# A change to a kernel

A Trainium2 kernel in raw Bass. Each change is traced through the code before it is run; then its result is given, and at the end why.

## The inputs

From the reference program:

~~~python
kernel_name = 'mk_gnn_ffn_d4_gnn_r16_3dbe13'
~~~

The reference program's inputs, by name, type and shape:

~~~text
x: float32 [3125, 256]
src: int32 [50000]
dst: int32 [50000]
edge_attr_3: float32 [50000, 3]
L0_gnn_W0: float32 [256, 256]
L0_gnn_b0: float32 [256]
L0_gnn_g0: float32 [256]
L0_gnn_beta0: float32 [256]
L0_gnn_W1: float32 [256, 256]
L0_gnn_b1: float32 [256]
L0_gnn_g1: float32 [256]
L0_gnn_beta1: float32 [256]
L0_ffn_gate_w: float32 [256, 8]
L0_ffn_gate_b: float32 [8]
L0_ffn_w1: float32 [8, 256, 1024]
L0_ffn_b1: float32 [8, 1024]
L0_ffn_w2: float32 [8, 1024, 256]
L0_ffn_b2: float32 [8, 256]
L1_gnn_W1: float32 [256, 512]
L1_gnn_b1: float32 [512]
L1_gnn_g1: float32 [512]
L1_gnn_be1: float32 [512]
L1_gnn_W2: float32 [512, 512]
L1_gnn_b2: float32 [512]
L1_gnn_g2: float32 [512]
L1_gnn_be2: float32 [512]
L1_gnn_W3: float32 [512, 256]
L1_gnn_b3: float32 [256]
L1_ffn_Wg: float32 [256, 8]
L1_ffn_bg: float32 [8]
L1_ffn_bias: float32 [8]
L1_ffn_W1: float32 [8, 256, 512]
L1_ffn_b1: float32 [8, 512]
L1_ffn_W2: float32 [8, 512, 256]
L1_ffn_b2: float32 [8, 256]
L2_gnn_W: float32 [256, 256]
L2_gnn_a_src: float32 [8, 32]
L2_gnn_a_dst: float32 [8, 32]
L2_gnn_edge_W: float32 [256, 3]
L2_gnn_edge_b: float32 [256]
L2_gnn_bias: float32 [256]
L2_ffn_Wr: float32 [256, 8]
L2_ffn_br: float32 [8]
L2_ffn_W1: float32 [8, 256, 256]
L2_ffn_b1: float32 [8, 256]
L2_ffn_g1: float32 [8, 256]
L2_ffn_be1: float32 [8, 256]
L2_ffn_m1: float32 [8, 256]
L2_ffn_v1: float32 [8, 256]
L2_ffn_W2: float32 [8, 256, 256]
L2_ffn_b2: float32 [8, 256]
L2_ffn_g2: float32 [8, 256]
L2_ffn_be2: float32 [8, 256]
L2_ffn_m2: float32 [8, 256]
L2_ffn_v2: float32 [8, 256]
L2_ffn_Wo: float32 [8, 256, 256]
L2_ffn_bo: float32 [8, 256]
L3_gnn_W: float32 [256, 256]
L3_gnn_att_src: float32 [4, 64]
L3_gnn_att_dst: float32 [4, 64]
L3_gnn_bias: float32 [256]
L3_ffn_Wg: float32 [256, 8]
L3_ffn_bg: float32 [8]
L3_ffn_W1: float32 [8, 256, 512]
L3_ffn_b1: float32 [8, 512]
L3_ffn_W2: float32 [8, 512, 256]
L3_ffn_b2: float32 [8, 256]
~~~

## The kernel

This version passes the check below. Parts that the changes do not touch are left out, as marked.

~~~python
import numpy as np
import concourse.bass as bass
from concourse import mybir
F32, I32, BF16 = mybir.dt.float32, mybir.dt.int32, mybir.dt.bfloat16
ALU, ACT, AX = mybir.AluOpType, mybir.ActivationFunctionType, mybir.AxisListType
ds = bass.ds
P = 128
NODES, D = 3125, 256
B = 125
NBLK = NODES // B
EDGES = 50000
EC = EDGES // B
SC = -(-EDGES // P)
HEAD = 48
EXP = 8
URS = {0: 512, 1: 256, 3: 256}
UNITS = {0: EXP, 1: (2 * NODES + EXP * (URS[1] - 1)) // URS[1], 3: (2 * NODES + EXP * (URS[3] - 1)) // URS[3]}
# ... lines 18 to 23 stand in the diff
NTMIN = EDGES // P + NBLK
NT = 416
EU = 8
EG = EU // 2
assert NTMIN <= NT and NT % EU == 0 and EC % EU == 0
PF = 8
RT = 16
NBANK = 8
BW = RT + RT // NBANK
BIG = float(2.0 ** 100)
XW = NBLK * D
# ... lines 35 to 37 left out
C_ID, C_IOTA, C_STRICT, C_UPTO, C_ONE, C_TILE, C_EPS = 0, 128, 256, 381, 506, 634, 1050
C_SPARE, C_STEP = 1054, 1079
C_ROW = C_STEP + max(STEPS.values())
C_BELOW = C_ROW + 1
# ... lines 42 to 57 left out
def col_at(name):
    at = 0
    for n, w in COLS:
        if n == name:
            return at
        at += w
# ... lines 64 to 66 left out
        self.eng, self.sem, self.n, self.i, self.per, self.k = eng, sem, 0, None, 0, 0
    def enter(self, i, per):
        self.i, self.per, self.k = i, per, 0
# ... lines 70 to 75 left out
    def link(self, ins):
        if self.i is None:
            self.n += 1
        else:
            self.k += 1
        ins.then_inc(self.sem, 1)
        self.eng.wait_ge(self.sem, self.value())
# ... lines 83 to 85 left out
class Mem:
# ... lines 87 to 91 left out
    def sb(self, name, shape, dtype):
        return self.nc.alloc_sbuf_tensor(self.name(name), shape, dtype)
    def psum(self, name):
        return self.nc.alloc_psum_tensor(self.name(name), [P, 512], F32)
    def sem(self, name):
        return self.nc.alloc_semaphore(self.name(name))
def build(nc, a, out, upto=99):
    m = Mem(nc)
    sb = m.sb
    m.X = sb("x_res", [B, XW], F32)
    m.bufa = sb("bufa", [P, BUFW], F32)
    m.bufb = sb("bufb", [P, BUFW], F32)
    m.cst = sb("cst", [P, C_END], F32)
    m.rows = sb("rows", [P, ROWN], F32)
    m.cols = sb("cols", [P, COLN], F32)
    m.lists = {k: sb(f"list_{k}", [P, NT * PF], F32) for k in ("src", "dst")}
    m.blk = {"dst": sb("blk_dst", [1, NT], I32)}
    m.banks = {k: sb(f"banks_{k}", [1, NT // RT * BW], I32) for k in ("src", "dst")}
    m.quads = sb("quads", [1, NT // EG * (EG + 1)], I32)
    m.ends = {k: sb(f"ends_{k}", [1, 32], I32) for k in ("src", "dst")}
    m.fresh = sb("fresh", [P, NT], F32)
    m.slots = sb("slots", [P, NT], I32)
    m.seg = sb("seg", [P, 64], F32)
# ... lines 115 to 132 stand in the diff
    load(nc, m)
    bin_slots(nc, m, "src", None)
    bin_slots(nc, m, "dst", "src")
    m.placed = m.moved = 0
    m.block_regs = {}
    X, XN, AGG = m.X, m.bufb[:B, 0:XW], m.bufa
    layernorm(nc, m, X[:], XN, meanwhile(m, 2))
    for l in range(2):
        store_table(nc, m, XN, m.table, D)
        aggregate(nc, m, "src", m.table, D, True, True, Arena(m.bufb[:, XW:]))
        sage_layer(nc, m, l, XN)
    residual(nc, m, XN)
    if upto >= 1:
        ffn(nc, m, 0, XN)
    if upto >= 2:
        layernorm(nc, m, X[:], XN, fetch_list(m))
        gcn(nc, m, XN)
    if upto >= 3:
        ffn(nc, m, 1, XN)
    if upto >= 4:
        gat(nc, m, 2, XN)
    if upto >= 5:
        ffn(nc, m, 2, XN)
    if upto >= 6:
        gat(nc, m, 3, XN)
    if upto >= 7:
        ffn(nc, m, 3, XN)
# ... lines 160 to 163 left out
            def _(sp):
                sp.dma_start(out.rearrange("(t p) w -> p t w", p=B),
                             m.X[:, :].rearrange("p (t w) -> p t w", w=D)).then_inc(stored, 16)
                sp.wait_ge(stored, 16)
def load(nc, m):
    with nc.cleanup_on_exit():
        loaded = m.sem("loaded")
        with nc.Block() as block:
            @block.sync
            def _(sp):
                sp.dma_start(m.cst[:, :], m.a["consts"]).then_inc(loaded, 16)
                sp.dma_start(m.rows[:, :], m.a["rows"]).then_inc(loaded, 16)
                sp.dma_start(m.cols[:, :], m.a["cols"]).then_inc(loaded, 16)
                sp.dma_start(m.X[:, :].rearrange("p (t w) -> p t w", w=D),
# ... lines 178 to 190 stand in the diff
    def also(block):
        r0 = m.placed
        m.placed = r0 + rounds
        sent = m.sem("sent")
        block.gpsimd(lambda pool: scatter_records(pool, m, "dst", r0 * EU, m.placed * EU, sent))
    return also
def fetch_list(m):
    def also(block):
        assert m.placed == EC // EU
        listed = m.sem("listed")
        @block.sync
        def _(sp):
            sp.dma_start(m.lists["dst"][:, :], m.ldram["dst"][0:P * NT, :].rearrange("(p c) f -> p (c f)", p=P)
                         ).then_inc(listed, 16)
            sp.wait_ge(listed, 16)
    return also
def move_records(m, tiles):
    def also(block):
# ... lines 209 to 212 left out
        def _(pool):
            for c in range(c0, c0 + tiles):
                pool.indirect_dma_start(
                    out=m.lsorted, out_offset=bass.IndirectOffsetOnAxis(ap=m.slots[:, c:c + 1], axis=0),
                    in_=m.lists["dst"][:, c * PF:(c + 1) * PF], in_offset=None).then_inc(moved, 16)
            pool.wait_ge(moved, 16 * tiles)
    return also
def bin_slots(nc, m, key, other_list):
    count_degree = key == "dst"
    rows, cols = (B, EC) if key == "dst" else (P, SC)
    inputs = ("dst", "src") if key == "dst" else ("by_src", "by_src_dst")
    with nc.cleanup_on_exit():
        sb, sem = m.sb, m.sem
        wa = m.bufa[:rows, :]
        names = ["key", "hi", "lo", "onehot", "scan", "tmp", "rank", "zero", "slot"]
        W = {n: wa[:, i * cols:(i + 1) * cols] for i, n in enumerate(names)}
        keyi = wa[:, 9 * cols:10 * cols].bitcast(I32)
        othi = wa[:, 10 * cols:11 * cols].bitcast(I32)
        iq = wa[:, 11 * cols:12 * cols].bitcast(I32)
        iq2 = wa[:, 12 * cols:13 * cols].bitcast(I32)
# ... lines 233 to 239 stand in the diff
        cnt, base, ti = cnt[:rows], base[:rows], ti[:rows]
        tii, none = small[:, 192:192 + NBLK].bitcast(I32), small[:, 224:224 + NBLK]
        ohl = sb("ohl", [B, 2, 5, B], BF16)
        ohh = sb("ohh", [B, 2, 5, NBLK], BF16)
        blkall = sb("blkall", [P, NT], F32)
        blkf = blkall[0:1, :]
        banki = wa[0:1, 17 * cols:17 * cols + NT].bitcast(I32)
# ... lines 247 to 249 left out
        edges_in, filled, steps, counted = sem("edges_in"), sem("filled"), sem("steps"), sem("counted")
# ... lines 251 to 254 left out
        zeros = m.bufb[:, 6750:6750 + CLEAR // P * D]
        sent, listed, slotted, packed = sem("sent"), sem("listed"), sem("slotted"), sem("packed")
        with nc.Block() as block:
            @block.sync
            def _(sp):
# ... lines 260 to 263 left out
                if clear_tokens:
                    sp.wait_ge(blank, 1)
                    for u in range(SPARE // CLEAR):
                        sp.dma_start(m.tokens[u * CLEAR:(u + 1) * CLEAR, :].rearrange("(t p) w -> p t w", p=P),
                                     zeros.rearrange("p (t w) -> p t w", w=D)).then_inc(tokens_clear, 16)
                sp.wait_ge(filled, 1)
                sp.dma_start(m.ldram[key][0:P * NT, :].rearrange("(p c) f -> p (c f)", p=P), fill).then_inc(prefilled, 16)
# ... lines 271 to 274 left out
                if clear_tokens:
                    sp.wait_ge(tokens_clear, 16 * (SPARE // CLEAR))
                if other_list:
                    sp.wait_ge(sent, 16 * (SC - HEAD))
                    sp.dma_start(m.lists[other_list][:, :],
                                 m.ldram[other_list][0:P * NT, :].rearrange("(p c) f -> p (c f)", p=P)
# ... lines 281 to 283 left out
            def _(pool):
                if other_list:
                    scatter_records(pool, m, other_list, HEAD, SC, sent)
                else:
                    pool.wait_ge(prefilled, 16)
                    pool.wait_ge(packed, 2)
                    pool.wait_ge(slotted, 1)
                    scatter_records(pool, m, key, 0, HEAD, sent)
            @block.tensor
            def _(pe):
# ... lines 294 to 297 left out
                if count_degree:
                    pe.matmul(pd[:B, 0:NBLK], m.cst[:B, C_ONE:C_ONE + B], W["zero"][:, 0:NBLK], start=True,
                              stop=True, skip_group_check=True)
                    with pe.Fori(0, EC // 10) as i:
# ... lines 302 to 308 left out
            def _(v):
                c = Chain(v, steps)
                link = c.link
                fv = fill.rearrange("p (c f) -> p c f", f=PF)
# ... lines 313 to 320 left out
                link(v.memset(pay, 0.0))
                v.wait_ge(edges_in, 48 if key == "dst" else 32)
                link(v.tensor_copy(W["key"], keyi))
                link(v.tensor_scalar(W["hi"], W["key"], float(B), None, ALU.is_ge))
                for b in range(2, NBLK if key == "dst" else NBLK + 1):
                    link(v.scalar_tensor_tensor(W["hi"], W["key"], float(B * b), W["hi"], ALU.is_ge, ALU.add))
                link(v.scalar_tensor_tensor(W["lo"], W["hi"], -float(B), W["key"], ALU.mult, ALU.add))
                with v.Fori(0, NBLK) as b:
# ... lines 329 to 332 left out
                    link(v.tensor_tensor(W["tmp"], W["onehot"], W["scan"], ALU.mult))
                    link(v.tensor_tensor(W["rank"], W["rank"], W["tmp"], ALU.add))
                c.leave(NBLK)
                v.tensor_scalar(tiles[:rows], cnt, 1.0, None, ALU.mult).then_inc(counted, 1)
                v.memset(none, 0.0)
                if key == "src":
                    v.tensor_copy(payv[:, :, 0].bitcast(I32), othi).then_inc(packed, 1)
                    v.tensor_copy(payv[:, :, 1], W["lo"]).then_inc(packed, 1)
                v.wait_ge(prefixed, 1)
                link(v.tensor_scalar(tot, ps[:, 32:32 + NBLK], 1.0, float(P - 1), ALU.max, ALU.add))
# ... lines 343 to 345 left out
                link(v.tensor_tensor_scan(tstart, tiles, none, 0.0, ALU.add, ALU.add))
                link(v.tensor_tensor(tstart, tstart, tiles, ALU.subtract))
                link(v.tensor_scalar(ti, tstart[:rows], float(P), -1.0, ALU.mult, ALU.add))
                link(v.tensor_tensor(base, ti, ps[:rows, 0:NBLK], ALU.add))
                with v.Fori(0, NBLK) as b:
                    c.enter(b, 2)
                    link(v.tensor_scalar(W["tmp"], W["hi"], iota[:, ds(b, 1)], base[:, ds(b, 1)], ALU.is_equal,
                                         ALU.mult))
                    link(v.tensor_tensor(W["slot"], W["slot"], W["tmp"], ALU.add))
# ... lines 355 to 359 left out
                link(v.tensor_copy(W["tmp"], iq))
                link(v.tensor_copy(W["scan"], iq2))
                link(v.scalar_tensor_tensor(W["slot"], W["tmp"], float(NT), W["scan"], ALU.mult, ALU.add))
                if key == "dst":
                    v.tensor_copy(slot_new, W["slot"])
                else:
                    spare = m.cst[:, C_TILE:C_TILE + SC]
                    link(v.tensor_scalar(W["tmp"], spare, float(P * NT), None, ALU.add))
                    link(v.scalar_tensor_tensor(W["tmp"], W["hi"], float(NBLK), W["tmp"], ALU.is_ge, ALU.mult))
                    link(v.tensor_tensor(W["slot"], W["slot"], W["tmp"], ALU.add))
                    v.tensor_copy(m.slots[:, 0:SC], W["slot"]).then_inc(slotted, 1)
                tile = m.cst[:, C_TILE:C_TILE + NT]
# ... lines 372 to 381 left out
                if key == "dst":
# ... lines 383 to 393 left out
                    link(v.tensor_tensor(small[0:1, 300:300 + NBLK], m.seg[0:1, 0:NBLK], m.seg[0:1, 32:32 + NBLK], ALU.add))
                    link(v.tensor_scalar(small[0:1, 300:300 + NBLK], small[0:1, 300:300 + NBLK], -1.0, None, ALU.add))
                    v.tensor_copy(m.bounds[:, 32:32 + NBLK], small[0:1, 300:300 + NBLK])
                v.memset(endf, float(NT))
# ... lines 398 to 406 left out
                if key == "dst":
                    v.tensor_copy(payv[:, :, 0].bitcast(I32), othi)
                    v.tensor_copy(payv[:, :, 1], W["lo"])
                    v.tensor_copy(payv[:, :, 2:5], attr.rearrange("p (c f) -> p c f", f=3))
                    link(v.memset(payv[:, :, 5:6], 1.0))
                if count_degree:
                    v.sem_inc(hot_used, 2)
                    with v.Fori(0, EC // 10) as i:
# ... lines 415 to 420 left out
                                last = v.tensor_scalar(ohh[:, g, q, :], iota, W["hi"][:, ds(col, 1)], None,
                                                       ALU.is_equal)
                            last.then_inc(hot, 1)
                    v.wait_ge(hot_used, 2 + EC // 5)
# ... lines 425 to 433 stand in the diff
        sem = m.sem
        st = m.small[:B, 0:6 * NBLK]
        f = st.rearrange("p (t s) -> p s t", s=6)
        mean, var, dif, std, inv, nb = [m.small[:B, 200 + 32 * i:200 + 32 * i + NBLK] for i in range(6)]
        steps, var_ready, std_ready = sem("steps"), sem("var_ready"), sem("std_ready")
        with nc.Block() as block:
# ... lines 440 to 442 left out
            def _(v):
                c = Chain(v, steps)
                link = c.link
                with v.Fori(0, NBLK // TU) as i:
                    c.enter(i, 1)
                    for k in range(TU):
                        ins = v.bn_stats(st[:, ds((i * TU + k) * 6, 6)], src[:, ds((i * TU + k) * D, D)])
# ... lines 450 to 461 left out
                with v.Fori(0, NBLK // TU) as i:
                    for k in range(TU):
                        t = i * TU + k
                        v.tensor_scalar(dst[:, ds(t * D, D)], src[:, ds(t * D, D)], inv[:, ds(t, 1)],
                                        nb[:, ds(t, 1)], ALU.mult, ALU.add)
            @block.scalar
            def _(act):
                act.wait_ge(var_ready, 1)
                act.activation(std, var, ACT.Sqrt, bias=m.cst[:B, C_EPS:C_EPS + 1]).then_inc(std_ready, 1)
def store_table(nc, m, src, table, width):
    with nc.cleanup_on_exit():
        stored = m.sem("stored")
        with nc.Block() as block:
            @block.sync
            def _(sp):
                sp.dma_start(table.rearrange("(t p) w -> p t w", p=B),
                             src.rearrange("p (t w) -> p t w", w=width)).then_inc(stored, 16)
                sp.wait_ge(stored, 16)
GROUPS = NT // EG
RING = 4
# ... lines 482 to 511 left out
class Arena:
    def __init__(self, view):
        self.view, self.at = view, 0
    def take(self, parts, shape, dtype=F32):
        n = int(np.prod(shape))
        cols = (n + 1) // 2 if dtype == BF16 else n
        v = self.view[:parts, self.at:self.at + cols]
        self.at += cols
        assert self.at <= self.view.shape[1]
        if dtype == BF16:
            v = v.bitcast(BF16)[:, 0:n]
        if len(shape) == 2:
            v = v.rearrange("p (a b) -> p a b", b=shape[1])
        return v
def fields(m, key):
    return m.lists[key][:, :].rearrange("p (c f) -> p c f", f=PF)
def pool_gathers(pool, m, key, free, unit, table, rows, gathered, stored=None):
    lst = fields(m, key)
    for t in range(NT):
# ... lines 531 to 535 left out
        pool.indirect_dma_start(
            out=rows(t % RT), out_offset=None, in_=table,
            in_offset=bass.IndirectOffsetOnAxis(ap=lst[:, t, 0:1].bitcast(I32), axis=0)).then_inc(gathered[g % RING], 16)
# ... lines 539 to 567 left out
class Banks:
# ... lines 569 to 575 left out
        self.at = [pe.snap(r, min_val=0, max_val=(NBANK - 1) * 512) for r in regs]
    def free_of(self, pe, i, h):
        at = i * BW + RT + h
# ... lines 579 to 581 left out
def aggregate(nc, m, key, table, width, count, clear, space):
# ... lines 583 to 585 left out
    with nc.cleanup_on_exit():
        sem = m.sem
        rows, onehot = space.take(P, [RT, W]), space.take(P, [RT, B])
# ... lines 589 to 591 left out
        cleared, measured, hot_ready = sem("cleared"), sem("measured"), sem("hot_ready")
        summed, taken, free = sem("summed"), sem("taken"), sem("free")
        gathered = [sem(f"gathered{g}") for g in range(RING)]
        with nc.Block() as block:
            @block.vector
            def _(v):
                if count:
                    v.memset(rows[:, :, width:W], 1.0).then_inc(cleared, 1)
                    v.wait_ge(cleared, 1)
# ... lines 601 to 613 left out
            def _(pool):
                pool_gathers(pool, m, key, summed, EG, table, lambda k: rows[:, k, 0:width], gathered)
            @block.scalar
            def _(act):
                act.sem_inc(hot_ready, 2)
                def one_hots(i, g):
                    act_onehots(act, m, lst, i, g, dist, onehot, measured, hot_ready,
                                (summed, i * RT + (g * EG + EG)))
                over_groups(act, (one_hots, 0))
            @block.tensor
            def _(pe):
                if count:
                    pe.wait_ge(cleared, 1)
# ... lines 627 to 641 left out
        self.base, self.first, self.rows = space.take(B, [NT]), space.take(P, [NT]), space.take(P, [NT])
        tables = space.at
        self.at, self.row, self.x, self.y = (space.take(P, [NT]) for _ in range(4))
        self.pick = space.take(B, [2 * GROUPS - 1])
        space.at = tables
        self.lows, self.member, self.parts = (
            space.take(P, [4 * P], BF16), space.take(NBLK, [NT]), space.take(NBLK, [3 * P]))
def quads_of(pe, m, i, g):
# ... lines 650 to 652 left out
    at = (i * RING + g) * (EG + 1)
# ... lines 654 to 656 left out
def aggregate_ranked(nc, m, acc, table, r):
    lst = fields(m, "dst")
    with nc.cleanup_on_exit():
        sem = m.sem
        space, more = Arena(m.bufb), Arena(m.bufa[:, XW:])
        rows, onehot = space.take(P, [RT, D]), space.take(P, [RT, B])
# ... lines 663 to 669 left out
        same = [m.psum(f"same{k}") for k in range(2)]
# ... lines 671 to 673 left out
        compared, lifted, counted, picked, ranked, steps = (
            sem(n) for n in ("compared", "lifted", "counted", "picked", "ranked", "steps"))
# ... lines 676 to 679 left out
        with nc.Block() as block:
            @block.sync
            def _(sp):
                for c in range(NT // EU):
                    if c >= 2:
                        sp.wait_ge(compared, (c - 1) * 2)
                    sp.dma_start(lows[:, c % 2, :], m.lows[c:c + 1, :].broadcast_to([P, EU * P])
                                 ).then_inc(lows_in[c % 2], 16)
                for k in range(2):
                    sp.wait_ge(lows_in[k], 16 * (NT // EU // 2))
            @block.gpsimd
            def _(pool):
                pool_gathers(pool, m, "dst", summed, EG, table, lambda k: rows[:, k, :], gathered)
            @block.vector
            def _(v):
# ... lines 695 to 706 left out
                def compare(i, g):
# ... lines 708 to 712 left out
                    v.tensor_scalar(same[g % 2][:B, :], lows[:B, c % 2, n % 2 * EG * P:(n % 2 + 1) * EG * P],
                                    m.cst[:B, C_ROW:C_ROW + 1], None, ALU.is_equal).then_inc(compared, 1)
# ... lines 715 to 719 left out
                def count(i, g):
# ... lines 721 to 756 left out
            def _(pe):
                pe.sem_inc(summed, RT)
                pe.wait_ge(prepared, 5)
                def products(i, g):
                    at, block_free = quads_of(pe, m, i, g)
# ... lines 762 to 778 left out
def place_ranks(v, m, r, ps, lst, link):
    at, row, x, y = r.at, r.row, r.x, r.y
# ... lines 781 to 806 left out
def token_linear(nc, m, src, wdram, wide, evac, stage_add=None, keep=None, also=None):
    with nc.cleanup_on_exit():
        sb, sem = m.sb, m.sem
# ... lines 810 to 815 left out
        with nc.Block() as block:
# ... lines 817 to 819 left out
            def _(sp):
                sp.dma_start(w[:, :, :], wdram).then_inc(w_in, 16)
                sp.wait_ge(w_in, 16)
            @block.vector
            def _(v):
                v.sem_inc(out_done, TU)
                v.sem_inc(kept, TU)
                def stage(i, k):
                    t = i * TU + k
                    v.wait_ge(turned, t + 1)
                    if stage_add:
                        scale, other, ow = stage_add
                        v.scalar_tensor_tensor(st[:, k, :], other[:, ds(t * ow, D)], scale[:, ds(t, 1)],
                                               src[:, ds(t * D, D)], ALU.mult, ALU.add).then_inc(staged, 1)
                    else:
                        v.tensor_scalar(st[:, k, :], src[:, ds(t * D, D)], 1.0, None, ALU.mult).then_inc(staged, 1)
# ... lines 836 to 849 left out
            def _(act):
                def lift(i, k):
                    t = i * TU + k
                    act.wait_ge(turned, t + (1 + TU))
                    act.wait_ge(product, t + 1)
                    if keep is not None:
                        act.wait_ge(kept, t + 1)
                    act.activation(stT[:, k, :], ps[k][:, 0:2 * B], ACT.Copy).then_inc(lifted, 1)
                over(act, NBLK, TU, (lift, 0))
# ... lines 859 to 878 left out
def norm_linear(nc, m, XN, wdram, wide, evac, keep=None, also=None):
    with nc.cleanup_on_exit():
        sb, sem = m.sb, m.sem
        X = m.X
# ... lines 883 to 896 left out
        with nc.Block() as block:
# ... lines 898 to 900 left out
            def _(sp):
                sp.dma_start(w[:, :, :], wdram).then_inc(w_in, 16)
                sp.wait_ge(w_in, 16)
            @block.vector
            def _(v):
# ... lines 906 to 920 left out
                def norm(t):
                    v.tensor_scalar(XN[:, t * D:(t + 1) * D], X[:, t * D:(t + 1) * D], inv[:, t:t + 1],
# ... lines 923 to 932 left out
            def _(act):
                act.wait_ge(var_ready, 1)
                act.activation(std, var, ACT.Sqrt, bias=m.cst[:B, C_EPS:C_EPS + 1]).then_inc(std_ready, 1)
                for t in range(NBLK):
                    act.wait_ge(turned, t + 1)
                    if t >= TU:
                        act.wait_ge(product, t - TU + 1)
                    act.activation(turned_at(t), ps[t % TU][:, 0:2 * B].rearrange("p (h b) -> p h b", h=2),
                                   ACT.Copy).then_inc(lifted, 1)
            @block.tensor
            def _(pe):
                def transposes(t):
# ... lines 945 to 947 left out
                    for h in range(2):
                        tr = pe.transpose(ps[t % TU][:, h * B:(h + 1) * B], XN[:, t * D + h * P:t * D + (h + 1) * P],
# ... lines 950 to 963 left out
def sage_layer(nc, m, l, XN):
    W = D + 1
    acc = m.bufa[:B, 0:NBLK * W]
    deg = acc.rearrange("p (t w) -> p t w", w=W)[:, :, D]
    rdeg = m.small[:B, 400:400 + NBLK]
    H = m.bufb[:B, XW:2 * XW]
# ... lines 970 to 973 left out
            def _(v):
                c = Chain(v, steps)
                c.link(v.tensor_scalar(rdeg, deg, 1.0, None, ALU.max))
                c.link(v.reciprocal(rdeg, rdeg))
    at = row_at(f"L0_gnn_b{l}")
    bias = m.rows[:B, at:at + D]
    token_linear(nc, m, XN, m.a[f"L0_gnn_W{l}"], D,
# ... lines 981 to 983 left out
    with nc.cleanup_on_exit():
# ... lines 985 to 987 left out
        with nc.Block() as block:
            meanwhile(m, 2)(block)
            @block.vector
            def _(v):
                c = Chain(v, steps)
                hv = H.rearrange("p (t w) -> p t w", w=D)
                c.link(v.tensor_tensor(hv, hv, g.unsqueeze(1).broadcast_to([B, NBLK, D]), ALU.mult))
                v.tensor_tensor(hv, hv, be.unsqueeze(1).broadcast_to([B, NBLK, D]), ALU.add).then_inc(affine, 1)
                v.wait_ge(gate, 1)
                v.tensor_tensor(XN, H, m.bufa[:B, 0:XW], ALU.mult)
            @block.scalar
            def _(act):
                act.wait_ge(affine, 1)
                act.activation(m.bufa[:B, 0:XW], H, ACT.Sigmoid).then_inc(gate, 1)
def residual(nc, m, src):
    with nc.cleanup_on_exit():
        with nc.Block() as block:
            @block.vector
            def _(v):
                v.tensor_tensor(m.X[:, :], m.X[:, :], src, ALU.add)
def spread(ap, n):
    return ap.unsqueeze(2).broadcast_to([ap.shape[0], ap.shape[1], n])
FFN = {0: dict(F=1024, act=ACT.Relu), 1: dict(F=512, act=ACT.Relu), 2: dict(F=256, act=ACT.Relu),
       3: dict(F=512, act=ACT.Gelu)}
def gates(nc, m, l, LG, coef):
    G = NBLK * EXP
    with nc.cleanup_on_exit():
        sem = m.sem
        mx, sm, ix, t1 = [m.small[:B, 600 + 32 * i:600 + 32 * i + NBLK] for i in range(4)]
        w1 = m.small[:B, 730:730 + NBLK]
        E = m.small[:B, 760:760 + G]
        OH = m.small[:B, 960:960 + G]
# ... lines 1020 to 1024 left out
        zero, ucount, ustart, hits = (m.sb(n, [B, w], F32) for n, w in (
            ("zero", NBLK), ("ucount", EXP), ("ustart", EXP), ("hits", UNITS[1] * EXP)))
        posn, kept, away = (m.sb(n, [B, NBLK], F32) for n in ("posn", "kept", "away"))
        uf = m.sb("uf", [1, UNITS[1]], F32)
        ps = m.psum("ps")
        steps, shifted, exped, picked, counted = (sem(n) for n in ("steps", "shifted", "exped", "picked", "counted"))
        UR, NS = URS.get(l), STEPS.get(l)
        with nc.Block() as block:
            @block.vector
            def _(v):
                c = Chain(v, steps)
                link = c.link
                def first_max(values, largest, onehot):
                    link(v.tensor_tensor(a1, values, spread(largest, EXP), ALU.is_equal))
                    link(v.tensor_scalar(a1, a1, -float(EXP), float(EXP), ALU.mult, ALU.add))
# ... lines 1040 to 1051 left out
                                         m.cst[:B, C_STEP:C_STEP + NS].unsqueeze(1).broadcast_to([B, EXP, NS]),
                                         ALU.is_gt))
                    link(v.tensor_reduce(ucount[:, :], h3, AX.X, ALU.add))
                    link(v.tensor_tensor(a2, a2, tot, ALU.subtract))
                    link(v.tensor_tensor(a2, a2, v3(ps[:B, 0:G]), ALU.add))
# ... lines 1057 to 1064 stand in the diff
                    v.wait_ge(exped, 1)
                    link(v.tensor_reduce(sm, ev, AX.X, ALU.add))
                    link(v.reciprocal(sm, sm))
                    if l == 2:
                        v.tensor_tensor(cf, ev, spread(sm, EXP), ALU.mult)
# ... lines 1070 to 1073 left out
                    link(v.tensor_tensor(a1, a2, oh, ALU.mult))
                    link(v.tensor_reduce(posn[:, :], a1, AX.X, ALU.add))
                    link(v.tensor_scalar(kept[:, :], posn[:, :], float(CAP), None, ALU.is_le))
                    link(v.tensor_tensor(t1, mx, sm, ALU.mult))
# ... lines 1078 to 1089 stand in the diff
                link(v.scalar_tensor_tensor(a3, first, -BIG, lg, ALU.mult, ALU.add))
                link(v.tensor_reduce(sm, a3, AX.X, ALU.max))
                first_max(a3, sm, second)
                link(v.tensor_tensor(oh, first, second, ALU.add))
# ... lines 1094 to 1096 left out
                link(v.tensor_scalar(ucount[:, :], ustart[:, :], float(UR), -1.0, ALU.mult, ALU.add))
# ... lines 1098 to 1100 left out
                U = UNITS[l]
# ... lines 1102 to 1117 left out
            def _(act):
                if l in (0, 2):
                    act.wait_ge(shifted, 1)
                    act.activation(E, E, ACT.Exp).then_inc(exped, 1)
                if l == 1:
                    act.wait_ge(shifted, 1)
                    act.activation(t1, t1, ACT.Exp).then_inc(exped, 1)
            @block.tensor
            def _(pe):
                if l != 2:
                    pe.wait_ge(picked, 1)
                    pe.matmul(ps[:B, 0:G], m.cst[:B, C_UPTO:C_UPTO + B], OH, start=True, stop=True)
                    pe.matmul(ps[:B, 256:256 + G], m.cst[:B, C_ONE:C_ONE + B], OH, start=True,
                              stop=True).then_inc(counted, 1)
def ffn(nc, m, l, XN):
    LG = m.small[:B, 0:NBLK * EXP]
    coef = m.small[:B, 200:200 + NBLK * EXP]
    XT = m.bufa[:, 0:2 * NODES]
    gb = m.rows[:B, row_at({0: "L0_ffn_gate_b", 1: "L1_ffn_bg", 2: "L2_ffn_br", 3: "L3_ffn_bg"}[l]):][:, 0:EXP]
    norm_linear(nc, m, XN, m.a[GATES[l]], EXP,
# ... lines 1138 to 1144 left out
                def _(v):
                    lg = LG.rearrange("p (t e) -> p t e", e=EXP)
                    b = m.rows[:B, row_at("L1_ffn_bias"):][:, 0:EXP].unsqueeze(1).broadcast_to([B, NBLK, EXP])
                    v.tensor_tensor(lg, lg, b, ALU.add)
    gates(nc, m, l, LG, coef)
    if l == 2:
        bias_out(nc, m, l, coef, m.X[:, :], False)
# ... lines 1152 to 1163 stand in the diff
            @block.gpsimd
            def _(pool):
                for t in range(NBLK):
# ... lines 1167 to 1176 stand in the diff
        with nc.Block() as block:
            @block.gpsimd
            def _(pool):
# ... lines 1180 to 1186 stand in the diff
            def _(v):
                for g in range(CH):
                    v.wait_ge(arrived[g], 16 * TU * K)
                    for k in range(K):
                        for t in range(g * TU, (g + 1) * TU):
                            w = m.weight[k][:, t:t + 1]
                            x = m.X[:, t * D:(t + 1) * D]
                            if K == 1:
                                v.tensor_scalar(got(t, k), got(t, k), w, None, ALU.mult)
                            else:
                                add = v.scalar_tensor_tensor(x, got(t, k), w, x, ALU.mult, ALU.add)
                        if K == 2 and k == 0:
                            add.then_inc(first_added, 1)
                            v.wait_ge(first_added, g + 1)
def unit_experts(nc, m, l, also=None):
    F, func, U, UR = FFN[l]["F"], FFN[l]["act"], UNITS[l], URS[l]
    FC, TT = F // P, UR // P
    NS = 2 if l == 0 else 3
    with nc.cleanup_on_exit():
        sem = m.sem
        wide, more = Arena(m.bufa), Arena(m.bufb)
# ... lines 1208 to 1223 left out
        with nc.Block() as block:
# ... lines 1225 to 1227 left out
            def _(sp):
                def load_unit(u):
                    k, e = u % NS, expert_of(sp, u)
                    sp.dma_start(xin[k], rows_of(m.tokens, u)).then_inc(rows_in[k], 16)
# ... lines 1232 to 1238 left out
                for u in range(U):
                    sp.wait_ge(y_out, (u + 1) * TT)
                    sp.dma_start(rows_of(m.answers, u), y[u % 2]).then_inc(stored[u % 2], 16)
# ... lines 1242 to 1309 left out
            def _(v):
                for u in range(U):
                    if u >= 2:
                        v.wait_ge(stored[u % 2], 16 * (u // 2))
                    for t in range(TT):
                        n = u * TT + t
                        v.wait_ge(y_ready, n + 1)
                        v.tensor_tensor(y[u % 2][:, t, :], psy[n % 2][:, 0:D], b2[u % NS], ALU.add).then_inc(y_out, 1)
def bias_out(nc, m, l, coef, Y, fresh):
    with nc.cleanup_on_exit():
        sb, sem = m.sb, m.sem
# ... lines 1321 to 1328 left out
            def _(sp):
                sp.dma_start(b2[:, :], m.a[B2S[l]]).then_inc(w_in, 16)
                sp.wait_ge(w_in, 16)
# ... lines 1332 to 1347 left out
            def _(act):
                with act.Fori(0, NBLK // TU) as i:
                    for k in range(TU):
                        act.wait_ge(turned, i * TU + (k + 1 + TU))
                        act.wait_ge(product, i * TU + TU)
                        act.activation(cT[:, k, :], ps[k][:EXP, 0:B], ACT.Copy).then_inc(lifted, 1)
# ... lines 1354 to 1373 left out
        sb, sem = m.sb, m.sem
# ... lines 1375 to 1514 left out
def gcn(nc, m, XN):
# ... lines 1516 to 1519 left out
    with nc.cleanup_on_exit():
        sem = m.sem
        rooted, steps, lifted, turned, sent = (sem(n) for n in ("rooted", "steps", "lifted", "turned", "sent"))
        before, based, tabled, member, expanded = (
            sem(n) for n in ("before", "based", "tabled", "member", "expanded"))
        plow, pb, pt = m.psum("plow"), m.psum("pb"), m.psum("pt")
        pe3 = [m.psum(f"pe{k}") for k in range(3)]
        ahead, base, none, end = (m.small[:B, 600 + 32 * k:600 + 32 * k + NBLK] for k in range(4))
# ... lines 1528 to 1530 left out
        with nc.Block() as block:
            @block.sync
            def _(sp):
                sp.wait_ge(lifted, 1)
                sp.dma_start(m.lows.rearrange("c (t e) -> (c t) e", e=P).rearrange("(q r) e -> r q e", q=4),
                             r.lows[:Q].rearrange("p (q e) -> p q e", e=P)).then_inc(sent, 16)
                sp.wait_ge(sent, 16)
# ... lines 1538 to 1555 left out
            def _(act):
                act.activation(dinv, m.deg, ACT.Sqrt, bias=m.cst[:B, C_ONE:C_ONE + 1]).then_inc(rooted, 1)
                act.wait_ge(turned, 1)
                act.activation(r.lows[:Q], plow[:Q, 0:4 * P], ACT.Copy).then_inc(lifted, 1)
# ... lines 1560 to 1628 left out
            def _(v):
                with v.Fori(0, NBLK // TU) as i:
                    v.wait_ge(turned, i * TU + TU)
                    for k in range(TU):
                        t = i * TU + k
                        v.tensor_scalar(st[:, k, :], src[:, ds(t * width, width)], scale[:, ds(t, 1)], None,
                                        ALU.mult).then_inc(staged, 1)
# ... lines 1636 to 1669 left out
            def _(sp):
                sp.dma_start(w[:, :, :], m.a[wname]).then_inc(w_in, 16)
                sp.wait_ge(w_in, 16)
# ... lines 1673 to 1685 left out
            def _(act):
                act.sem_inc(lifted, 8)
                with act.Fori(0, CH) as c:
                    for half, (t0, tn) in enumerate(HALVES):
                        for f in range(4):
                            hold(act, ready, c * 8 + (half * 4 + f + 1))
                            act.activation(dst[:, ds(c * (TU * B) + (f * NODES + t0 * B), tn * B)],
                                           ps[half * 4 + f][:, 0:tn * B], ACT.Identity,
                                           bias=bias[:, f:f + 1]).then_inc(lifted, 1)
def batch_stats(nc, m, HT, n, bns):
    with nc.cleanup_on_exit():
# ... lines 1697 to 1700 left out
        with nc.Block() as block:
            @block.vector
            def _(v):
                c = Chain(v, steps)
                for ch in range(2 * CH):
                    t0, tn = HALVES[ch % 2]
                    at = (ch // 2) * TU * B + t0 * B
# ... lines 1708 to 1721 left out
            def _(act):
                act.wait_ge(var_ready, 1)
                act.activation(std[:, :], mv[:, :, 1], ACT.Sqrt,
                               bias=m.cst[:, C_EPS:C_EPS + 1]).then_inc(std_ready, 1)
# ... lines 1726 to 1734 left out
            def _(sp):
                sp.dma_start(w[:, :, :], m.a[wname]).then_inc(w_in, 16)
                sp.wait_ge(w_in, 16)
            @block.scalar
            def _(act):
                with act.Fori(0, NBLK // TU) as i:
                    hold(act, product, i * TU + TU)
                    for k in range(TU):
                        for f in range(4):
                            up = act.activation(st[:, k, f * B:(f + 1) * B],
                                                HT[:, ds((i * TU + k) * B + f * NODES, B)], ACT.Relu,
                                                bias=bns[:, 4 + f:5 + f], scale=bns[:, f:f + 1])
                        up.then_inc(staged, 1)
# ... lines 1748 to 1760 left out
            def _(v):
                v.sem_inc(taken, TU)
                with v.Fori(0, NBLK // TU) as i:
                    for k in range(TU):
                        t = i * TU + k
                        v.wait_ge(product, i * TU + (k + 1 + TU))
                        v.tensor_scalar(dst[:, ds(t * wide, wide)], ps[k][:B, 0:wide], dinv[:, ds(t, 1)], None,
                                        ALU.mult).then_inc(taken, 1)
def gat(nc, m, l, XN):
# ... lines 1770 to 1786 left out
    with nc.cleanup_on_exit():
        steps, tables = m.sem("steps"), m.sem("tables")
        ready = m.sem("ready")
        tmp = m.bufb[:B, 0:XW]
        with nc.Block() as block:
            @block.vector
            def _(v):
# ... lines 1794 to 1796 left out
                v.tensor_reduce(asrc, tmp.rearrange("p (q c) -> p q c", c=C), AX.X, ALU.add).then_inc(ready, 1)
# ... lines 1798 to 1805 left out
            def _(sp):
                rowsa = m.tablea[H].rearrange("(t p) w -> p t w", p=B)
                sp.dma_start(rowsa[:, :, 0:D], hb3[:, :, 0:D]).then_inc(tables, 16)
                if l == 2:
                    sp.dma_start(m.lists["dst"][:, :], m.lsorted[0:P * NT, :].rearrange("(p c) f -> p (c f)", p=P)
                                 ).then_inc(tables, 16)
                sp.wait_ge(ready, 1)
                sp.dma_start(rowsa[:, :, D:W], t3(asrc)).then_inc(tables, 16)
                sp.wait_ge(tables, 48 if l == 2 else 32)
# ... lines 1815 to 1856 left out
            def _(act):
                if l == 3:
                    act.wait_ge(squared, 1)
                    act.activation(ss, ss, ACT.Sqrt).then_inc(rooted, 1)
# ... lines 1861 to 1864 left out
        sb, sem, psum = m.sb, m.sem, m.psum
        space = Arena(m.bufb[:, NT * 8:])
        sums, part = (space.take(P, [RT, H]) for _ in range(2))
        rows = Arena(m.bufa[:, NBLK * W:]).take(P, [RT, W])
# ... lines 1869 to 1882 left out
            def _(sp):
                sp.dma_start(ew, m.a["edge_w"]).then_inc(w_in, 16)
                sp.wait_ge(w_in, 16)
                pass_rows(sp, m, rows, gathered, stored)
            @block.gpsimd
            def _(pool):
                pool_gathers(pool, m, "dst", scored, 1, m.tablea[H], lambda k: rows[:, k, :], gathered, stored)
# ... lines 1890 to 1974 left out
        sem = m.sem
        space = Arena(m.bufb[:, NT * 8:])
        sums = space.take(P, [RT, H])
        rows = Arena(m.bufa[:, NBLK * W:]).take(P, [RT, W])
# ... lines 1979 to 1987 left out
            def _(sp):
                pass_rows(sp, m, rows, gathered, stored)
            @block.gpsimd
            def _(pool):
                pool_gathers(pool, m, "dst", scored, 1, m.tablea[H], lambda k: rows[:, k, :], gathered, stored)
# ... lines 1993 to 2034 left out
            def _(act):
                act.sem_inc(lifted, 2)
                def lift(i, g):
                    act.wait_ge(turned, i * RING + (g + 1 + RING))
                    act.wait_ge(spread_done, i * RING + (g + 1))
                    act.activation(onehotT[:, ring(g), :].rearrange("p c e -> p (c e)"), pt[g % 2][:B, 0:EG * P],
                                   ACT.Copy).then_inc(lifted, 1)
                over_groups(act, (lift, 0))
# ... lines 2043 to 2048 left out
        sem = m.sem
        space, rowspace = Arena(m.bufb[:, NT * 8:]), Arena(m.lists["src"])
        spare = spare or space
        up, down = space.take(P, [NT, H]), space.take(P, [NT, H])
# ... lines 2053 to 2056 left out
        R = rowspace.take(NP, [4 * 2, P])
# ... lines 2058 to 2135 left out
            def _(pool):
                for b in range(NBLK):
                    for k, bound in ((2, first_of), (3, last_of)):
                        t = bound(pool, b)
                        o = pool.tensor_copy(of(ends[k], b), low[:, ds(t, 1)].broadcast_to([P, H]))
                o.then_inc(gotten, 1)
                pool.tensor_copy(raised, a3).then_inc(copied, 1)
                pool.tensor_copy(lowered, a3).then_inc(copied, 1)
# ... lines 2144 to 2168 left out
def join_self(nc, m, H, hb3, self_e, acc3):
# ... lines 2170 to 2172 left out
    with nc.cleanup_on_exit():
        top, both = (m.small[:B, 700 + N * k:700 + N * k + N] for k in range(2))
        none = m.small[:B, 1000:1000 + NBLK]
        steps, shifted, exped = m.sem("steps"), m.sem("shifted"), m.sem("exped")
        tmp = m.lists["src"]
# ... lines 2178 to 2199 left out
            def _(act):
                act.wait_ge(shifted, 1)
                act.activation(top, top, ACT.Exp)
                act.activation(self_e, self_e, ACT.Exp).then_inc(exped, 1)
# ... lines 2204 to 2209 left out
        sem = m.sem
        space = Arena(m.bufa[:, NBLK * (D + H):])
        rows, onehot = space.take(P, [RT, D]), space.take(P, [RT, B])
# ... lines 2213 to 2221 left out
            def _(sp):
                for g in range(NT // EG):
                    sp.wait_ge(msg_ready, g + 1)
                    sp.dma_start(rows[:, ring(g % RING), :], m.passed[g].rearrange("p (k w) -> p k w", w=D)
                                 ).then_inc(loaded[g % RING], 16)
# ... lines 2227 to 2336 left out
~~~

## The check

Each version is built for the chip and then run in the instruction-level simulator with its race detector on. The run must end, and the outputs must be finite and agree with the reference within bounds. A version can fail by a data race, a semaphore race, a deadlock, NaN or inf, wrong values, a read of memory that it has not written, or a refusal by the build. The simulator fills memory that was never written with NaN and refuses most reads of bytes that still belong to an earlier tile.

## Change 1, to the kernel above

~~~diff
--- before.py
+++ after.py
@@ -18,6 +18,7 @@
 STEPS = {l: -(-NODES // URS[l]) for l in URS}
 SPARE = max(UNITS[l] * URS[l] for l in URS)
 CLEAR = 4 * P
+AWAY = SPARE + NODES
 assert SPARE % CLEAR == 0
 CAP = 489
 TU = 5
@@ -115,18 +116,18 @@
     m.bounds = sb("bounds", [1, 64], I32)
     m.small = sb("small", [P, 1400], F32)
     m.weight = [m.small[:B, 200 + 32 * k:200 + 32 * k + NBLK] for k in range(2)]
-    m.answer_row, m.token_row = ([m.small[:B, at + 32 * k:at + 32 * k + NBLK].bitcast(I32) for k in range(2)]
+    m.answer_row, m.token_row = ([m.small[:, at + 32 * k:at + 32 * k + NBLK].bitcast(I32) for k in range(2)]
                                  for at in (264, 328))
     m.deg = m.small[:B, 1300:1325]
     m.table = nc.dram_tensor("table", (NODES, D), F32, kind="Internal").ap()
     m.table2 = nc.dram_tensor("table2", (NODES, HID), F32, kind="Internal").ap()
     m.tablea = {h: nc.dram_tensor(f"tablea{h}", (NODES, D + h), F32, kind="Internal").ap() for h in (4, 8)}
     m.passed = nc.dram_tensor("passed", (NT // EG, P, EG * D), F32, kind="Internal").ap()
-    m.tokens = nc.dram_tensor("tokens", (SPARE + NODES, D), F32, kind="Internal").ap()
+    m.tokens = nc.dram_tensor("tokens", (AWAY + 2 * NBLK * P, D), F32, kind="Internal").ap()
     m.answers = nc.dram_tensor("answers", (SPARE, D), F32, kind="Internal").ap()
     m.units = sb("units", [1, UNITS[1]], I32)
     m.ldram = {k: nc.dram_tensor(f"edges_{k}", (P * NT + n, PF), F32, kind="Internal").ap()
-               for k, n in (("src", NT), ("dst", 0))}
+               for k, n in (("src", NT), ("dst", P * EC))}
     m.lsorted = nc.dram_tensor("edges_sorted", (2 * P * NT, PF), F32, kind="Internal").ap()
     m.lows = nc.dram_tensor("lows", (NT // EU, EU * P), BF16, kind="Internal").ap()
     m.a = a
@@ -178,13 +179,12 @@
                              m.a["x"].rearrange("(t p) w -> p t w", p=B)).then_inc(loaded, 16)
                 sp.wait_ge(loaded, 64)
 def records(m, key):
-    return m.bufb[:, 0:SC * PF] if key == "src" else m.lists["dst"][:B, 0:EC * PF]
+    return m.bufb[:, 0:SC * PF] if key == "src" else m.lists["dst"][:, 0:EC * PF]
 def scatter_records(pool, m, key, c0, c1, sent):
     pay = records(m, key)
-    rows = pay.shape[0]
     for c in range(c0, c1):
         pool.indirect_dma_start(
-            out=m.ldram[key], out_offset=bass.IndirectOffsetOnAxis(ap=m.slots[:rows, c:c + 1], axis=0),
+            out=m.ldram[key], out_offset=bass.IndirectOffsetOnAxis(ap=m.slots[:, c:c + 1], axis=0),
             in_=pay[:, c * PF:(c + 1) * PF], in_offset=None).then_inc(sent, 16)
     pool.wait_ge(sent, 16 * (c1 - c0))
 def meanwhile(m, rounds):
@@ -233,7 +233,7 @@
         attr = wa[:, 13 * cols:16 * cols]
         slot_new = wa[:, 16 * cols:17 * cols].bitcast(I32)
         pay = records(m, key)
-        payv = pay.rearrange("p (c f) -> p c f", f=PF)
+        payv = pay[:rows].rearrange("p (c f) -> p c f", f=PF)
         fill = m.bufb[:, 3400:3400 + NT * PF]
         small = m.small
         cnt, tot, tiles, tstart, base, ti = [small[:, 32 * i:32 * i + NBLK] for i in range(6)]
@@ -425,9 +425,22 @@
                     v.tensor_copy(m.deg, pd[:B, 0:NBLK])
     if key == "dst":
         with nc.cleanup_on_exit():
+            cleared = m.sem("cleared")
             with nc.Block() as block:
+                @block.gpsimd
+                def _(pool):
+                    pool.memset(m.bufb[:, 0:XW], 0.0)
                 @block.vector
                 def _(v):
+                    count, row = m.cst[:, C_TILE:C_TILE + EC], m.cst[:, C_ROW:C_ROW + 1]
+                    tmp = m.bufa[:, 0:EC]
+                    v.tensor_scalar(tmp, count, float(P), row, ALU.mult, ALU.add).then_inc(cleared, 1)
+                    v.wait_ge(cleared, 1)
+                    for k in range(2):
+                        v.tensor_scalar(m.answer_row[k], tmp[:, 0:NBLK], 0.0, None, ALU.mult)
+                        v.tensor_scalar(m.token_row[k], tmp[:, 0:NBLK], float(AWAY + k * NBLK * P), None, ALU.add)
+                    v.tensor_scalar(m.slots[:, 0:EC], tmp, float(P * NT), None, ALU.add).then_inc(cleared, 1)
+                    v.wait_ge(cleared, 2)
                     v.tensor_copy(m.slots[:B, 0:EC], slot_new)
 def layernorm(nc, m, src, dst, also=None):
     with nc.cleanup_on_exit():
@@ -1057,8 +1070,8 @@
                 def row_of(onehot, k):
                     link(v.tensor_tensor(a1, a2, onehot, ALU.mult))
                     link(v.tensor_reduce(posn[:, :], a1, AX.X, ALU.add))
-                    link(v.tensor_copy(m.answer_row[k], posn[:, :]))
-                    link(v.tensor_copy(m.token_row[k], posn[:, :]))
+                    link(v.tensor_copy(m.answer_row[k][:B], posn[:, :]))
+                    link(v.tensor_copy(m.token_row[k][:B], posn[:, :]))
                 link(v.tensor_reduce(mx, lg, AX.X, ALU.max))
                 if l in (0, 2):
                     v.tensor_tensor(ev, lg, spread(mx, EXP), ALU.subtract).then_inc(shifted, 1)
@@ -1078,12 +1091,12 @@
                     v.tensor_tensor(m.weight[0], kept[:, :], t1, ALU.mult)
                     link(v.tensor_scalar(posn[:, :], posn[:, :], float(CAP), -1.0, ALU.min, ALU.add))
                     link(v.scalar_tensor_tensor(posn[:, :], ix, float(UR), posn[:, :], ALU.mult, ALU.add))
-                    v.tensor_copy(m.answer_row[0], posn[:, :])
+                    v.tensor_copy(m.answer_row[0][:B], posn[:, :])
                     link(v.tensor_tensor(away[:, :], m.cst[:B, C_SPARE:C_SPARE + NBLK], posn[:, :], ALU.subtract))
                     link(v.tensor_scalar(kept[:, :], kept[:, :], -1.0, 1.0, ALU.mult, ALU.add))
                     link(v.tensor_tensor(away[:, :], away[:, :], kept[:, :], ALU.mult))
                     link(v.tensor_tensor(posn[:, :], posn[:, :], away[:, :], ALU.add))
-                    v.tensor_copy(m.token_row[0], posn[:, :])
+                    v.tensor_copy(m.token_row[0][:B], posn[:, :])
                     v.tensor_copy(m.units[0:1, 0:EXP], m.cst[0:1, C_IOTA:C_IOTA + EXP])
                     return
                 first_max(lg, mx, first)
@@ -1152,12 +1165,12 @@
         dense_experts(nc, m, XT, coef, m.X[:, :])
         return
     K = 1 if l == 0 else 2
-    send_tokens(nc, m, K, XN)
+    send_tokens(nc, m, K)
     unit_experts(nc, m, l, meanwhile(m, 22) if l == 0 else move_records(m, NT - m.moved) if l == 1 else None)
     take_answers(nc, m, l, K)
     if l == 0:
         finite_residual(nc, m, m.bufb[:B, 0:XW], meanwhile(m, 5))
-def send_tokens(nc, m, K, XN):
+def send_tokens(nc, m, K):
     with nc.cleanup_on_exit():
         sent = m.sem("sent")
         with nc.Block() as block:
@@ -1167,10 +1180,11 @@
                     for k in range(K):
                         pool.indirect_dma_start(
                             out=m.tokens, out_offset=bass.IndirectOffsetOnAxis(ap=m.token_row[k][:, t:t + 1], axis=0),
-                            in_=XN[:, t * D:(t + 1) * D], in_offset=None).then_inc(sent, 16)
+                            in_=m.bufb[:, t * D:(t + 1) * D], in_offset=None).then_inc(sent, 16)
                 pool.wait_ge(sent, 16 * NBLK * K)
 def take_answers(nc, m, l, K):
-    got = lambda t, k: m.bufb[:B, (k * NBLK + t) * D:(k * NBLK + t + 1) * D]
+    place = lambda t, k: m.bufb[:, (k * NBLK + t) * D:(k * NBLK + t + 1) * D]
+    got = lambda t, k: place(t, k)[:B]
     with nc.cleanup_on_exit():
         arrived = [m.sem(f"arrived{g}") for g in range(CH)]
         first_added = m.sem("first_added")
@@ -1180,7 +1194,7 @@
                 for t in range(NBLK):
                     for k in range(K):
                         pool.indirect_dma_start(
-                            out=got(t, k), out_offset=None, in_=m.answers[0:UNITS[l] * URS[l], :],
+                            out=place(t, k), out_offset=None, in_=m.answers[0:UNITS[l] * URS[l], :],
                             in_offset=bass.IndirectOffsetOnAxis(ap=m.answer_row[k][:, t:t + 1], axis=0)
                         ).then_inc(arrived[t // TU], 16)
             @block.vector
~~~

### Trace

1. The diff, hunk by hunk.
- `AWAY = SPARE + NODES` is a new constant.
- `answer_row`/`token_row` become 128-partition views of `m.small` (columns 264, 296, 328, 360). `tokens` grows to `AWAY + 2*NBLK*P` rows and `ldram["dst"]` by `P*EC` rows.
- `records("dst")` covers 128 partitions, and `scatter_records` uses `m.slots[:, c:c+1]`.
- `payv` is taken from `pay[:rows]`.
- The final "dst" block gains a semaphore `cleared`, a Pool memset of `bufb[:, 0:XW]`, and Vector writes of the pad rows of `answer_row`, `token_row` and `slots`.
- `row_of` and the top-1 path write `[:B]` slices.
- `send_tokens` drops `XN` and sends `m.bufb[:, t*D:...]`.
- `take_answers` gathers into 128-partition `place`, and computes on `got = place[:B]`.

2. Index sizes. `URS[1]=256`, and `UNITS[1]=(6250+8*255)//256=8290//256=32`, so 32*256=8192. `UNITS[0]*512=4096`. Hence SPARE=8192, AWAY=8192+3125=11317, and `tokens` has 11317+6400=17717 rows. A pad index is `AWAY + k*3200 + t*128 + row`. For k=0, t=0, row=125 it is 11442; for k=1, t=24, row=127 it is 11317+3200+3072+127=17716, the last row. The indices do not repeat within or between the DMAs of one send, so duplicate destinations are avoided. The Trainium skill's DMA page warns that a destination index repeated within one DMA keeps only one writer.

3. The values behind these: is `C_TILE` the plain column number? Its width is 1050-634=416=NT. The passing "src" path adds `float(P * NT)` to `spare = m.cst[:, C_TILE:C_TILE + SC]` and scatters into a table of `P*NT+NT` rows, which fits values 0 to 415. The name `C_ROW` and the compare `m.cst[:B, C_ROW:C_ROW + 1]` against low parts fit a partition index; its value on partitions 125 to 127 is in a constant not shown. The `cst` load fills all 128 partitions, so the bytes are written.

4. Edge slots. Pads are `P*NT + c*128 + row`, from 53248+125 to 53248+399*128+127=104447. The table has 53248+51200=104448 rows. All are below 2^24, so fp32 is exact. Prefill and `fetch_list` slice `[0:P * NT, :]`, hence pad rows are never read back.

5. New payload partitions: who writes `lists["dst"][125:128, 0:3200]` before the scatter reads it? `link(v.memset(pay, 0.0))` uses `pay`, not `payv`, and `pay` is now 128 partitions wide. That memset is linked and lies in an earlier block. `payv = pay[:rows]` keeps the compute writes at 125 partitions, matching `othi`, `W["lo"]` and `attr`. For "src", rows=P and the slice changes nothing.

6. The setup block on Vector. `tmp` is bufa columns 0 to 399; `slot_new` is columns 6400 to 6799 of bufa, so it survives. The write of `tmp` raises `cleared` to 1 and `wait_ge(cleared, 1)` precedes its readers. The VectorE page says program order alone does not make a same-engine read-after-write safe, and here a semaphore is present. Four row writes go to disjoint 25-column ranges. The slots write raises `cleared` to 2, and `v.wait_ge(cleared, 2)` orders it before the overlapping `tensor_copy(m.slots[:B, 0:EC], slot_new)`. Only Vector increments the semaphore, with no other increment that could satisfy either wait.

7. Legality of those instructions: `tensor_scalar(tmp, count, float(P), row, ...)` mixes an immediate with an fp32 [P,1] operand, both starting at partition 0. Outputs to I32 views from fp32 follow the conversion already used for `m.slots` through `tensor_copy`. The memset is SBUF only, which GpSimd may write.

8. Does the Pool memset race? In its own block Vector touches bufa, cst, small and slots, never bufb. Before it, bufb held the "src" records (columns 0 to 3127) and `fill` (3400 to 6727). The "src" scatter ends with `pool.wait_ge(sent, 16 * (c1 - c0))`. The wait for the "dst" prefill falls in omitted lines; `layernorm` wrote the same columns in the very next block before this change, and the scatters of `meanwhile` rely on the prefill too. The next writer, `layernorm`, is in a later block.

9. Slots lifetime: are "src" slots overwritten too early? The remaining "src" scatters (48 to 390) run inside the dst binning block and are waited on there; the `slots` writes come in the block after it. The `meanwhile` scatters come later still.

10. Do the pad rows in `m.small[125:128, 264:385]` survive until the FFNs? Printed users take `m.small[:B, ...]`: layernorm (200 to 385), `LG`, `coef`, gates, gcn, `join_self`. `bin_slots` uses full-height `small`, but before the pads are written. Some gat and batch lines are omitted; no printed line writes those partitions. In `gates` the copies are now `m.answer_row[k][:B]` and `m.token_row[k][:B]`, so a shape of 125 matches `posn` and the pads are left alone.

11. `send_tokens` source. `XN` was `m.bufb[:B, 0:XW]`, so rows 0 to 124 are the same data. Partitions 125 to 127 were zeroed once; for l=0 the preceding aggregate uses `Arena(m.bufb[:, XW:])`, so they stay zero up to the first send. For l=1 and l=3 they may hold leftovers of arenas. Those are written bytes, sent to rows from 11317 up, while `load_unit` reads unit rows below SPARE. Two BF16 values read as one fp32 have the upper one's exponent, so finite leftovers stay finite. Nothing computes on them.

12. `take_answers`. Pad indices are 0, and row 0 of `answers` is written by unit 0 in `sp.dma_start(rows_of(m.answers, u), y[u % 2])`. Each of the TU*K DMAs in a group still gives 16, so `16 * TU * K` holds: 80 for K=1, 160 for K=2. The gather reaches bufb column 2*6400=12800, as before, only three partitions lower. Could live data lie there? The unit arenas are done and `XT` is in bufa. `m.weight` and `got` remain 125 high, so the arithmetic shapes agree with `x`.

13. Weighing. Every widened access has an initialised source, an index within the enlarged tables and an unchanged semaphore count. The riskiest new access is the token scatter at layers 1 and 3, reading pad indices set once in `m.small`; it is covered by `v.tensor_scalar(m.token_row[k], ...)` plus the `[:B]` limits of every printed later writer. The remaining doubt is an omitted full-height write to `m.small`. The forecast is that the version passes.

Verdict before the run: it passes the check (chance of passing: 83 in 100).

### Result

The version passed the check. It also gave the right result on a Trainium2 chip.

## Why change 1 passed

A near version failed with a data race:

~~~text
RaceCondition: Single-core race (core 0)
WRITE(edges_dst) without proper synchronization with prior op WRITE(edges_dst) that updates sent_64 to 16, but this WRITE only waited on sent_64 >= 0 since its last clear or decrement (2 increments before that are not counted). Both are SDMA packets (numbered per (queue, engine) ring, over the whole run, in the order their producers registered them): prior is packet #391 on SWDGE queue 0 (qPoolDynamic) engine 15; current is packet #392 on SWDGE queue 0 (qPoolDynamic) engine 15: same ring (engine 15), but no packet from #391 up to (not including) #392 carries DMB or WB, and a bit on the later p [cut]
[cut]
~~~

From that version to this one (the hunks that bear on the fault; one other is left out):

~~~diff
--- before.py
+++ after.py
@@ -123,9 +124,9 @@
     m.tablea = {h: nc.dram_tensor(f"tablea{h}", (NODES, D + h), F32, kind="Internal").ap() for h in (4, 8)}
     m.passed = nc.dram_tensor("passed", (NT // EG, P, EG * D), F32, kind="Internal").ap()
-    m.tokens = nc.dram_tensor("tokens", (SPARE + NODES + 1, D), F32, kind="Internal").ap()
+    m.tokens = nc.dram_tensor("tokens", (AWAY + 2 * NBLK * P, D), F32, kind="Internal").ap()
     m.answers = nc.dram_tensor("answers", (SPARE, D), F32, kind="Internal").ap()
     m.units = sb("units", [1, UNITS[1]], I32)
     m.ldram = {k: nc.dram_tensor(f"edges_{k}", (P * NT + n, PF), F32, kind="Internal").ap()
-               for k, n in (("src", NT), ("dst", 1))}
+               for k, n in (("src", NT), ("dst", P * EC))}
     m.lsorted = nc.dram_tensor("edges_sorted", (2 * P * NT, PF), F32, kind="Internal").ap()
     m.lows = nc.dram_tensor("lows", (NT // EU, EU * P), BF16, kind="Internal").ap()
@@ -427,12 +428,18 @@
             cleared = m.sem("cleared")
             with nc.Block() as block:
+                @block.gpsimd
+                def _(pool):
+                    pool.memset(m.bufb[:, 0:XW], 0.0)
                 @block.vector
                 def _(v):
-                    none = m.cst[:, C_TILE:C_TILE + EC]
+                    count, row = m.cst[:, C_TILE:C_TILE + EC], m.cst[:, C_ROW:C_ROW + 1]
+                    tmp = m.bufa[:, 0:EC]
+                    v.tensor_scalar(tmp, count, float(P), row, ALU.mult, ALU.add).then_inc(cleared, 1)
+                    v.wait_ge(cleared, 1)
                     for k in range(2):
-                        v.tensor_scalar(m.answer_row[k], none[:, 0:NBLK], 0.0, None, ALU.mult)
-                        v.tensor_scalar(m.token_row[k], none[:, 0:NBLK], 0.0, float(SPARE + NODES), ALU.mult, ALU.add)
-                    v.tensor_scalar(m.slots[:, 0:EC], none, 0.0, float(P * NT), ALU.mult, ALU.add).then_inc(cleared, 1)
-                    v.wait_ge(cleared, 1)
+                        v.tensor_scalar(m.answer_row[k], tmp[:, 0:NBLK], 0.0, None, ALU.mult)
+                        v.tensor_scalar(m.token_row[k], tmp[:, 0:NBLK], float(AWAY + k * NBLK * P), None, ALU.add)
+                    v.tensor_scalar(m.slots[:, 0:EC], tmp, float(P * NT), None, ALU.add).then_inc(cleared, 1)
+                    v.wait_ge(cleared, 2)
                     v.tensor_copy(m.slots[:B, 0:EC], slot_new)
 def layernorm(nc, m, src, dst, also=None):
~~~

Widening the scatters to 128 partitions makes partitions 125 to 127 write pad records, and `scatter_records` waits only once, after its whole loop. No two pad writes may therefore share a row. The place that the message names is `ldram["dst"]`, the tensor `edges_dst`.

The near version set every pad slot with `v.tensor_scalar(m.slots[:, 0:EC], none, 0.0, float(P * NT), ALU.mult, ALU.add)`, that is, to row 53248. Three partitions of every column DMA wrote that one row. Its message names two writes to `edges_dst`, where the later waited only on `sent_64 >= 0`. The pair is likely two successive column scatters, on packets #391 and #392 of engine 15's ring.

Now `tmp` holds 128*c + row, and `v.tensor_scalar(m.slots[:, 0:EC], tmp, float(P * NT), None, ALU.add)` gives each pad its own row. The last is 53248 + 51072 + 127 = 104447, inside `P * NT` + `P * EC` = 104448 rows. The token pads get the same cure through `float(AWAY + k * NBLK * P)`; the near version's single token row was not the pair reported.

The deciding rule is in the message and in the Trainium skill's DMA page: two DMAs on one engine and queue that write the same bytes are not ordered without a completion wait.

The trace in hindsight. The forecast was right. Step 2 decided it for tokens: "The indices do not repeat within or between the DMAs of one send". Recounting gives 11442 for the first pad and 17716 for the last of 17717 rows. Step 4 printed the edge formula and its correct bound, 104447, but never said that this uniqueness is what avoids a race on `edges_dst`; step 13 ranked the token scatter as riskiest instead.



Step 3 left the `C_ROW` values on partitions 125 to 127 open, step 8 the prefill wait, and step 10 the omitted gat and batch lines; all rested on left-out lines. The passing run shows no race or bad access from them in this program.

To carry over. When an indirect scatter is widened to pad partitions and its DMAs are issued without waits between them, check that every pad index is unique within each DMA and across all of them, and that the table has a row for the largest.
